# A change to a kernel

A Trainium2 kernel in raw Bass. Each change is traced through the code before it is run; then its result is given, and at the end why.

## The inputs

From the reference program:

~~~python
kernel_name = 'mk_prb_d1_jaxref_r4_c800f6'
_drawn_inputs = setup_inputs
def setup_inputs(seed: int=0):
    np.random.seed(seed)
    _w = jnp.asarray
    def _L0_attn_setup():
        import jax, jax.numpy as jnp
        import numpy as np
        B, S, D = (2, 512, 256)
        N_HEADS, N_KV_HEADS = (16, 4)
        HEAD_DIM = D // N_HEADS
        KV_GROUPS = N_HEADS // N_KV_HEADS
        ROPE_BASE = 10000.0
        def _apply_rope(t, cos, sin):
            t1, t2 = jnp.split(t, 2, axis=-1)
            return jnp.concatenate([t1 * cos - t2 * sin, t1 * sin + t2 * cos], axis=-1)
        key = jax.random.key(seed)
        ks = jax.random.split(key, 5)
        s = 0.02
        return {'x': jax.random.normal(ks[0], (B, S, D), dtype=jnp.float32), 'wq': jax.random.normal(ks[1], (D, D), dtype=jnp.float32) * s, 'wk': jax.random.normal(ks[2], (D, N_KV_HEADS * HEAD_DIM), dtype=jnp.float32) * s, 'wv': jax.random.normal(ks[3], (D, N_KV_HEADS * HEAD_DIM), dtype=jnp.float32) * s, 'wo': jax.random.normal(ks[4], (D, D), dtype=jnp.float32) * s}
    _L0_attn_in = _L0_attn_setup()
    def _L0_ffn_setup():
        import jax, jax.numpy as jnp
        import numpy as np
        B, N, D = (4, 512, 256)
        SPARSITY = 0.01
        key = jax.random.key(seed)
        k1, k2, k3 = jax.random.split(key, 3)
        x = jax.random.normal(k1, (B, N, D), dtype=jnp.float32)
        spatial = jax.random.normal(k2, (D, D), dtype=jnp.float32) * 0.02
        freq = jnp.fft.fft(spatial, axis=-1)
        k = int(D * SPARSITY)
        mag = jnp.abs(freq)
        kth = jax.lax.top_k(mag, k)[0][:, -1:]
        w_sparse = jnp.where(mag >= kth, freq, 0.0 + 0j)
        bias = jax.random.normal(k3, (D,), dtype=jnp.float32) * 0.01
        return {'x': x, 'w_freq_real': jnp.real(w_sparse).astype(jnp.float32), 'w_freq_imag': jnp.imag(w_sparse).astype(jnp.float32), 'bias': bias}
    _L0_ffn_in = _L0_ffn_setup()
    _d = {'L0_attn_x': _L0_attn_in['x'], 'L0_attn_wq': _L0_attn_in['wq'], 'L0_attn_wk': _L0_attn_in['wk'], 'L0_attn_wv': _L0_attn_in['wv'], 'L0_attn_wo': _L0_attn_in['wo'], 'L0_ffn_w_freq_real': _L0_ffn_in['w_freq_real'], 'L0_ffn_w_freq_imag': _L0_ffn_in['w_freq_imag'], 'L0_ffn_bias': _L0_ffn_in['bias']}
    _x0 = _d['L0_attn_x']
    _d['L0_attn_x'] = jax.random.normal(jax.random.fold_in(jax.random.key(seed), 1), (2, 2048, 256), dtype=_x0.dtype)
    del _x0
    return _d
def setup_inputs(seed=0):
    import zlib
    import numpy as np
    out = dict(_drawn_inputs(seed))
    spreads = {}
    factors = {'L0_attn_wq': 8.0,
     'L0_attn_wk': 8.0,
     'L0_attn_wv': 8.0,
     'L0_attn_wo': 8.0,
     'L0_ffn_bias': 27.383}
    for name, (base, spread) in spreads.items():
        noise = np.random.default_rng([zlib.crc32(name.encode()), seed]).standard_normal(out[name].shape)
        drawn = base * np.exp(spread * noise) if base else spread * noise
        out[name] = jnp.asarray(drawn.astype(out[name].dtype))
    for name, factor in factors.items():
        out[name] = (out[name] * factor).astype(out[name].dtype)
    return out
~~~

## The kernel

This version passes the check below. Parts that the changes do not touch are left out, as marked.

~~~python
import concourse.bass as bass
from concourse import mybir
from contextlib import ExitStack
# ... lines 4 to 9 stand in the diff
    P = 128
    NB, SEQ, D = x.shape
    KV = 4
    HD = wk.shape[1] // KV
    NH = D // HD
    R = NH // KV
    HALF = HD // 2
    TILES = SEQ // P
    CH = 512
    CT = CH // P
    NJ = SEQ // CH
    STEPS = NJ * KV
    QK = D + KV * HD
# ... lines 23 to 34 stand in the diff
    PAIRED = 4
    FIRST = 1
# ... lines 37 to 47 stand in the diff
            return ctx.enter_context(nc.sbuf_tensor(name, shape, dt))
        def pb(name, shape, dt):
            return ctx.enter_context(nc.psum_tensor(name, shape, dt))
# ... lines 51 to 78 stand in the diff
        bias_r = sb("bias_r", [P, D], fp32)
        bias_c = sb("bias_c", [P, 3, D], bf16)
        bias_p = sb("bias_p", [P, D], bf16)
# ... lines 82 to 90 stand in the diff
        stat = sb("stat", [P, NB * TILES, 2], fp32)
        var = sb("var", [P, NB * TILES], fp32)
        std = sb("std", [P, NB * TILES], fp32)
        rstd = sb("rstd", [P, NB * TILES], fp32)
        tmp = sb("tmp", [P, NB * TILES], fp32)
# ... lines 96 to 118 stand in the diff
        def step_of(b, j, g):
            return b * STEPS + 4 * j + g
        def n_in_batch(j, g):
            return 4 * j + g
        def banks_before(b, j, g):
            return b * KV * sum(BANKS) + KV * sum(BANKS[:j]) + g * BANKS[j]
        def slots(engine, b, one):
            for j in range(NJ):
                low = 1 if j == 0 else 0
                high = KV - 1 if j == NJ - 1 else KV
                if low:
                    one(j, 0)
                with engine.Fori(low, high) as g:
# ... lines 132 to 140 stand in the diff
                part = [j * i + f for f in range(j)]
                part.insert(j // 2, TILES + i)
                for u in part:
                    diag = u - TILES if u >= TILES else None
                    count = R if diag is None else USES[j][diag]
                    banks += count
# ... lines 147 to 154 stand in the diff
                order += full[taken:upto] + [use]
                taken = upto
            return order
        A_USES = [(n, m, len(a_uses(n // KV)), use) for n in range(STEPS) for m, use in enumerate(a_uses(n // KV))]
# ... lines 159 to 161 left out
        PRE = 2 * len(a_uses(0))
        FIXED = 0.1
        def a_weight(v):
            heads, i, q = A_USES[v][3]
# ... lines 166 to 177 left out
        at, done, spent = PRE, sum(a_weight(v) for v in range(PRE)), 0.0
# ... lines 179 to 193 left out
        def score_bank(tail, k):
            if tail:
                return psA[:, k % 5 - RING, :] if k % 5 >= RING else psS[:, k % 5, :]
            return psS[:, k % RING, :]
# ... lines 198 to 204 left out
        def _(sp):
            def load_x(b):
                for c in range(NJ):
                    t0 = b * TILES + c * CT
# ... lines 209 to 217 stand in the diff
            sp.dma_start(bias_sb[:, :], bias.rearrange("(a n) -> a n", a=1).broadcast_to([P, D])).then_inc(S["bias_in"], 16)
            load_x(0)
            sp.dma_start(wq_raw, wq.rearrange("(c p) n -> p c n", p=P)).then_inc(S["w_in"], 16)
            sp.dma_start(w_sb[:, :, D:QK], wk.rearrange("(c p) n -> p c n", p=P)).then_inc(S["w_in"], 16)
            sp.dma_start(w_sb[:, :, QK:QKV], wv.rearrange("(c p) n -> p c n", p=P)).then_inc(S["w_in"], 16)
            sp.dma_start(rope_sb[:, :, :, :], rope.rearrange("m (t p) n -> p m t n", p=P)).then_inc(S["w_in"], 16)
            sp.dma_start(wo_sb[:, :, :], wo.rearrange("(c p) n -> p c n", p=P)).then_inc(S["w_in"], 16)
            for c in range(NJ):
# ... lines 226 to 232 stand in the diff
                    cc = b * NJ + c
                    sp.wait_ge(S["partsT_ready"], (cc + 1) * CT + CREDIT)
                    sp.dma_start(scratch[cc].rearrange("(k p) s -> p k s", p=P), pT[:, c % 2]).then_inc(S["parts_stored"], 16)
                    if c == NJ - 1:
# ... lines 237 to 250 stand in the diff
                    sp.dma_start(out_v[:, bass.ds(b * TILES + j * CT, CT), :], x_sb[:, bass.ds(b * TILES + j * CT, CT), :]).then_inc(S["out_stored"], 16)
            sp.wait_ge(S["out_stored"], NB * NJ * 16)
# ... lines 253 to 276 stand in the diff
                with pool.Fori(0, PAIRS // 2) as kk:
                    for u in range(2):
                        p = b * PAIRS + kk * 2 + u
                        pool.wait_ge(S["qk_ready"], 2 * p + 2 + CREDIT)
                        pool.wait_ge(S["rot_ready"], p + FIRST)
                        for e in range(2):
                            cos = rope_sb[:, 0, bass.ds(kk * 4 + u * 2 + e, 1), :].rearrange("p t n -> p t n").broadcast_to([P, 2 * QK // HD, HALF])
                            nc.gpsimd.tensor_tensor(rc[:, e, :].rearrange("p (h n) -> p h n", n=HALF),
# ... lines 285 to 292 left out
                            nc.gpsimd.tensor_tensor(xt, xt, ffn_sb[:, u, e, :], ALU.add).then_inc(S["base_ready"], 1)
                def one(j, g):
                    for u, (_, s0, _, banks, diag) in enumerate(units(j)):
# ... lines 296 to 298 left out
                        pool.sem_inc(S["unit_seen"], 1)
                        blk = prob[:, u % 2, :, s0:s0 + P]
                        nc.gpsimd.affine_select(out=blk, in_=blk, compare_op=ALU.is_ge, fill=0.0, base=0,
                                                pattern=[[0, R], [1, P]], channel_multiplier=-1).then_inc(S["diag_masked"], 1)
                slots(pool, b, one)
        @block.scalar
        def _(act):
            act.sem_inc(S["xnT_ready"], CREDIT)
            act.sem_inc(S["qk_ready"], CREDIT)
            act.sem_inc(S["v_ready"], CREDIT)
            act.sem_inc(S["ffn_copied"], CREDIT)
            act.sem_inc(S["partsT_ready"], CREDIT)
# ... lines 311 to 321 left out
            for c in range(KC):
                act.wait_ge(S["m_acc"], c + 1)
                nc.scalar.activation(w_sb[:, c, QKV:QKV + D], psS[:, c, 0:D], ACT.Copy).then_inc(S["m_copied"], 1)
            with act.Fori(0, NB) as b:
                def body(kb, u, do_x, do_qk, do_t):
                    if do_x:
# ... lines 328 to 334 stand in the diff
                        t = kb * 2 + 2 * (u - 1)
                        act.wait_ge(S["parts_ready"], p + 1)
                        for e in range(2):
                            act.wait_ge(S["qkv_ready"], 2 * p + e + 1)
                            nc.scalar.activation(v_sb[:, t + e:t + e + 1, :, 0:HD].rearrange("p o g d -> p (o g) d"),
                                                 psA[:, 2 * e, QK:QKV].rearrange("p (g d) -> p g d", g=KV), ACT.Copy).then_inc(S["v_ready"], 1)
                            nc.scalar.activation(qk_sb[:, par, e, :], psA[:, 2 * e, 0:QK], ACT.Copy).then_inc(S["qk_ready"], 1)
                            act.wait_ge(S["base_ready"], 2 * p - 2 + PAIRED)
                            act.wait_ge(S["ffn_ready"], 2 * p + e + 1 + PAIRED)
                            nc.scalar.activation(ffn_sb[:, par, e, :], psA[:, 2 * e + 1, 0:D], ACT.Copy).then_inc(S["ffn_copied"], 1)
                    if do_t:
                        p = b * PAIRS + kb + u - 3
# ... lines 347 to 357 stand in the diff
                    act.wait_ge(S["pv_done"], unit + CREDIT)
                    nc.scalar.activation(oraw[:, bass.ds(n, 1), :].rearrange("p o s -> p (o s)"), psO[:, :], ACT.Copy).then_inc(S["o_copied"], 1)
                def one(j, g):
                    tail = isinstance(g, int) and 4 * j + g == STEPS - 1
                    first = 4 * quads_before(b, j, g)
                    for u, (_, s0, count, banks, _) in enumerate(units(j)):
                        hp = R // count
                        w = CH - s0
                        act.wait_ge(S["pv_done"], first + u + 1)
# ... lines 367 to 373 stand in the diff
                            copy_sums(4 * j + g - 1, first)
                act.wait_ge(S["parts_stored"], ((b + 1) * NJ + CREDIT) * 16)
                slots(act, b, one)
                copy_sums(STEPS - 1, (b + 1) * 4 * QUADS)
                act.wait_ge(S["var_ready"], b + 2)
                nc.scalar.activation(std[:, TILES:2 * TILES], var[:, TILES:2 * TILES], ACT.Sqrt).then_inc(S["std_ready"], 1)
                def onT(j, i):
# ... lines 381 to 383 left out
                    nc.scalar.activation(o_nT[:, i % 2, :], psS[:, i % 2, 0:D], ACT.Copy).then_inc(S["onT_ready"], 1)
                with act.Fori(0, NJ) as j:
                    for i in range(CT):
                        onT(j, i)
        @block.vector
        def _(dve):
            dve.sem_inc(S["parts_ready"], CREDIT)
# ... lines 391 to 397 stand in the diff
            def moments(batch, done):
                bt = slice(batch * TILES, (batch + 1) * TILES)
                for t in range(batch * TILES, (batch + 1) * TILES):
                    if t % CT == 0:
                        dve.wait_ge(x_in[t // CT % NJ], (batch + 1) * 16)
                    nc.vector.bn_stats(bn[:, t, :], x_sb[:, t, :]).then_inc(S["bn_ready"], 1)
                dve.wait_ge(S["bn_ready"], (done + 1) * TILES)
                dve.sem_inc(S["stats_seen"], 1)
# ... lines 406 to 408 left out
                dve.sem_inc(S["stats_seen"], 1)
# ... lines 410 to 413 left out
                dve.sem_inc(S["stats_seen"], 1)
# ... lines 415 to 420 left out
                dve.sem_inc(S["stats_seen"], 1)
# ... lines 422 to 427 left out
            for k in range(3):
                nc.vector.tensor_copy(bias_c[:, k, :], left[:, :]).then_inc(S["bias_step"], 1)
                dve.wait_ge(S["bias_step"], 2 * k + 2)
                nc.vector.tensor_tensor(bias_r[:, :], left[:, :], bias_c[:, k, :], ALU.subtract).then_inc(S["bias_step"], 1)
                dve.wait_ge(S["bias_step"], 2 * k + 3)
                left = bias_r
                nc.vector.tensor_copy(bias_p[32 * k:32 * k + 1, :], bias_c[32 * k:32 * k + 1, k, :]).then_inc(S["bias_ready"], 1)
# ... lines 435 to 443 stand in the diff
                dve.sem_inc(S["stats_seen"], 1)
                def body(kb, u, do_n, do_r):
                    p = b * PAIRS + kb + u
# ... lines 447 to 459 left out
                    par = (u - 3) % 2
                    halves = lambda t: t.rearrange("p e (h m n) -> p e h m n", m=2, n=HALF)
                    dve.wait_ge(S["qk_ready"], 2 * q + 2 + CREDIT)
                    dve.wait_ge(S["rot_half"], q + FIRST)
                    for e in range(2):
                        sin = rope_sb[:, 1, bass.ds(kb * 2 + 2 * (u - 3) + e, 1), :].broadcast_to([P, QK // HD, HALF])
                        nc.vector.tensor_tensor(halves(rs)[:, e, :, 0, :], halves(qk_sb[:, par])[:, e, :, 1, :], sin, ALU.mult).then_inc(S["sin_ready"], 1)
                    if do_n:
# ... lines 468 to 474 stand in the diff
                    if do_n:
                        normalise(1)
# ... lines 477 to 491 stand in the diff
                with dve.Fori(0, (PAIRS - 4) // 2) as kk:
                    for u in range(2):
                        body(kk * 2, u + 4, True, True)
                for u in range(3):
                    body(PAIRS, u, False, True)
                def reduce(v):
                    n, m, count, (heads, i, q) = A_USES[v]
                    two = 2 * (v % 2)
                    if m == 0:
                        dve.wait_ge(S["smax_ready"], b * STEPS + n + FIRST)
                    dve.wait_ge(S["a_scores"], b * ALL + v + 1)
# ... lines 503 to 520 stand in the diff
                def shift(nl, n):
                    dve.wait_ge(S["spart2_ready"], n + FIRST)
# ... lines 523 to 534 stand in the diff
                for n in range(STEPS):
                    for u in range(4 * (n // KV + 1)):
                        while v < plan[n][u]:
# ... lines 538 to 540 left out
                dve.wait_ge(S["base_ready"], (b + 1) * TILES + PAIRED)
# ... lines 542 to 552 left out
                def add(j, i):
# ... lines 554 to 572 left out
        def _(pe):
            mm = nc.tensor.matmul
            pe.sem_inc(S["xn_transposed"], CREDIT)
            pe.sem_inc(S["ffn_ready"], PAIRED)
            pe.sem_inc(S["parts_transposed"], PAIRED)
            pe.sem_inc(S["pv_done"], CREDIT)
# ... lines 579 to 583 left out
            for m, terms in enumerate((((0, C), (1, SN)), ((1, C), (2, SN)))):
                for c in range(KC):
                    for k, (w, f) in enumerate(terms):
                        for d in range(KC):
                            last = mm(psA[:, 2 * m + c, 0:D], wf[:, w, d, c * P:(c + 1) * P], dft_sb[:, f, d, :],
                                      start=(k == 0 and d == 0), stop=(k == 1 and d == KC - 1))
                    last.then_inc(S["t_acc"], 1)
            pe.wait_ge(S["t_copied"], 4)
            for c in range(KC):
                for m, f in enumerate((C, SN)):
                    for d in range(KC):
                        last = mm(psS[:, c, 0:D], tT[:, m, d, c * P:(c + 1) * P], dft_sb[:, f, d, :],
# ... lines 596 to 604 stand in the diff
                    if do_x:
                        p = b * PAIRS + kb + u
                        pe.wait_ge(S["xn_ready"], 2 * p + 2 + FIRST)
# ... lines 608 to 614 stand in the diff
                        par = (u - 1) % 2
                        pe.wait_ge(S["xnT_ready"], p + 1 + CREDIT)
                        for e in range(2):
                            pe.wait_ge(S["qk_ready"], 2 * p + e + 1)
                            pe.wait_ge(S["v_ready"], 2 * p + e + 1)
                            for c in range(KC):
                                last = mm(psA[:, 2 * e, 0:QKV], xnT[:, par, e, c * P:(c + 1) * P], w_sb[:, c, 0:QKV], start=(c == 0), stop=(c == KC - 1))
                            last.then_inc(S["qkv_ready"], 1)
                            pe.wait_ge(S["ffn_copied"], 2 * p + e + 1)
                            mm(psA[:, 2 * e + 1, 0:D], ones[:, :], bias_p[:, :], start=True, stop=False)
                            for c in range(KC):
                                last = mm(psA[:, 2 * e + 1, 0:D], xnT[:, par, e, c * P:(c + 1) * P], w_sb[:, c, QKV:QKV + D], start=False, stop=(c == KC - 1))
                            last.then_inc(S["ffn_ready"], 1)
                    if do_t:
# ... lines 629 to 653 stand in the diff
                        pe.wait_ge(S["out_ready"], b * TILES + CREDIT)
                    body(k - k % 4, k % 4, k < PAIRS, 1 <= k <= PAIRS, k >= 3)
                    if k == PAIRS:
                        for name in ("qk_ready", "v_ready", "ffn_copied"):
# ... lines 658 to 663 left out
                def pv(j, g, u):
                    n = step_of(b, j, g)
                    tile, s0, _, banks, diag = units(j)[u]
# ... lines 667 to 672 left out
                    for r in range(R):
                        last = mm(psO[32 * r:32 * r + VW, s0:CH], v_sb[:, tile, g, :], prob[:, u % 2, r, s0:CH],
                                  start=(u == 0), stop=(u == 4 * j + 3), tile_position=(0, 32 * r))
                    last.then_inc(S["pv_done"], 1)
                def one(j, g):
                    n = step_of(b, j, g)
                    nl = n_in_batch(j, g)
# ... lines 680 to 686 stand in the diff
                        start = v
                        for k in range(count):
                            bank = banks - count + k
                            if not tail or bank < RING:
                                pe.wait_ge(S["probs_ready"], before + bank + 1)
                            elif bank < 5:
                                pe.wait_ge(S["a_reduced"], (b + 1) * ALL + CREDIT)
# ... lines 694 to 701 stand in the diff
                                if u > 0:
                                    pv(j, g, u - 1)
                                elif nl > 0:
                                    pv(*((j, g - 1, 4 * j + 3) if g > 0 else (j - 1, KV - 1, 4 * j - 1)))
                            for _ in range(early(plan[nl][u] - start, k)):
# ... lines 707 to 716 left out
                def tr_o(j, i):
                    t = b * TILES + 4 * j + i
                    pe.wait_ge(S["o_normed"], t + 1)
                    for g in range(KV):
                        last = nc.tensor.transpose(psA[:, i % 2, g * P:(g + 1) * P],
                                                   oraw[:, 4 * j + g, i * P:(i + 1) * P], ident[:, :])
                    last.then_inc(S["o_transposed"], 1)
                def tr_n(j, i):
# ... lines 725 to 727 left out
                    for c in range(KC):
                        last = nc.tensor.transpose(psS[:, i % 2, c * P:(c + 1) * P], o_n[:, i % 2, c * P:(c + 1) * P], ident[:, :])
                    last.then_inc(S["on_transposed"], 1)
                def project(j, i):
# ... lines 732 to 734 left out
                    for c in range(KC):
                        last = mm(psA[:, 2 + i % 2, 0:D], o_nT[:, i % 2, c * P:(c + 1) * P], wo_sb[:, c, :], start=(c == 0), stop=(c == KC - 1))
# ... lines 737 to 755 left out
        args.append(nc.dram_tensor(name, a.shape, _mybir.dt.from_np(a.dtype), kind="ExternalInput").ap())
# ... lines 757 to 768 left out
~~~

## The check

Each version is built for the chip and then run in the instruction-level simulator with its race detector on. The run must end, and the outputs must be finite and agree with the reference within bounds. A version can fail by a data race, a semaphore race, a deadlock, NaN or inf, wrong values, a read of memory that it has not written, or a refusal by the build. The simulator fills memory that was never written with NaN and refuses most reads of bytes that still belong to an earlier tile. The race detector takes semaphore waits and drains, with what follows from them, as order. Queue order serves between TensorE's matmuls and transposes, except in the row-tile case below; on another engine it does not order a compute instruction's write after an earlier compute instruction's read, whatever the distance. It also counts as data races, when nothing orders them, two engines on one PSUM bank and 32-partition quadrant, reads included; two matmuls from different row tiles of one tiling mode into one bank and quadrant; and two Pool instructions in which different Q7 cores both read or both write the same 16 partitions, the cores being counted from each operand's start partition. A wait on an engine's compute instruction covers its earlier compute instructions. Most reads of SBUF or PSUM bytes last written under another tensor's name are refused, padding included.

## Change 1, to the kernel above

~~~diff
--- before.py
+++ after.py
@@ -4,6 +4,7 @@
 def attention_fourier_block(nc, x, wq, wk, wv, wo, w_re, w_im, bias, dft, rope, out):
     fp32 = mybir.dt.float32
     bf16 = mybir.dt.bfloat16
+    f32r = mybir.dt.float32r
     ALU = mybir.AluOpType
     ACT = mybir.ActivationFunctionType
     AX = mybir.AxisListType
@@ -23,12 +24,16 @@
     QKV = QK + KV * HD
     KC = D // P
     PAIRS = TILES // 2
-    ROWS = 3 * 2 * HD
+    ROWS = 3 * HD
     SHIFT = 2
-    PARTS = 1024
+    HALF_K = 64
+    NP = 2
+    PARTS = NP * QK
     BLK = PARTS // P
+    QSLOTS = 2
+    BY_TILE = (0, 2, 1, 3)
     VW = 32
-    LOADS = 12
+    LOADS = 6
     NEG = -1.0e30
     EPS = 1e-5
     CREDIT = 2
@@ -37,11 +42,11 @@
     LOADED = 16
     QUADS = KV * NJ * (NJ + 1) // 2
     RING = 3
-    USES = ((4, 4, 2, 2), (4, 4, 2, 1), (4, 4, 4, 1), (4, 4, 2, 2))
+    USES = ((4, 4, 2, 2), (4, 4, 4, 2), (4, 4, 4, 4), (4, 4, 2, 2))
     BANKS = [16 * j + sum(USES[j]) for j in range(NJ)]
     x_v = x.rearrange("b (t p) d -> p (b t) d", p=P)
     out_v = out.rearrange("b (t p) d -> p (b t) d", p=P)
-    scratch = nc.dram_tensor("parts_scratch", [NB * NJ, PARTS, CH], bf16, kind="Internal").ap()
+    scratch = nc.dram_tensor("parts_scratch", [NB * NJ, PARTS, CH], fp32, kind="Internal").ap()
     ctx = ExitStack()
     with ctx:
         def sb(name, shape, dt):
@@ -51,28 +56,27 @@
         def sem(name):
             return ctx.enter_context(nc.semaphore(name))
         x_sb = sb("x_sb", [P, NB * TILES, D], fp32)
-        q_st = sb("q_st", [P, STEPS, R, CH], bf16)
-        k_st = sb("k_st", [P, KV, SEQ], bf16)
+        q_st = sb("q_st", [P, QSLOTS * KV, 2, CH], f32r)
+        k_st = sb("k_st", [P, KV, SEQ], f32r)
         v_sb = sb("v_sb", [P, TILES, KV, VW], fp32)
         share = sb("share", [P, 12288], fp32)
         prob = share[:, 0:4096].rearrange("p (u r s) -> p u r s", u=2, r=R)
         oraw = share[:, 4096:12288].rearrange("p (n s) -> p n s", n=STEPS)
-        pT = share[:, 0:4096].bitcast(bf16).rearrange("p (c k s) -> p c k s", c=2, k=BLK)
+        pT = share[:, 0:2 * BLK * CH].rearrange("p (c k s) -> p c k s", c=2, k=BLK)
         W2 = 2 * QK
-        qk_sb = share[:, 4096:4096 + 2 * W2].rearrange("p (u e n) -> p u e n", u=2, e=2)
-        rc = share[:, 5376:5376 + W2].rearrange("p (e n) -> p e n", e=2)
-        rs = share[:, 6016:6016 + W2].rearrange("p (e n) -> p e n", e=2)
-        rot = share[:, 6656:6656 + W2].rearrange("p (e n) -> p e n", e=2)
-        rest = share[:, 7296:7296 + W2].rearrange("p (e n) -> p e n", e=2)
-        ffn_sb = share[:, 7936:7936 + 4 * D].rearrange("p (u e n) -> p u e n", u=2, e=2)
+        qk_sb = share[:, 5120:5120 + 2 * W2].rearrange("p (u e n) -> p u e n", u=2, e=2)
+        rc = share[:, 6400:6400 + W2].rearrange("p (e n) -> p e n", e=2)
+        rs = share[:, 7040:7040 + W2].rearrange("p (e n) -> p e n", e=2)
+        rot = share[:, 7680:7680 + W2].rearrange("p (e n) -> p e n", e=2)
+        ffn_sb = share[:, 8320:8320 + 4 * D].rearrange("p (u e n) -> p u e n", u=2, e=2)
         NT = 2
         dft_sb = share[:, 0:NT * 512].rearrange("p (m c n) -> p m c n", m=NT, c=KC)
         wf = share[:, 4096:4096 + 1536].rearrange("p (m c n) -> p m c n", m=3, c=KC)
         wq_raw = share[:, 5632:6144].rearrange("p (c n) -> p c n", c=KC)
-        tT = share[:, 9216:9216 + 1024].rearrange("p (m c n) -> p m c n", m=2, c=KC)
+        tT = share[:, 9600:9600 + 1024].rearrange("p (m c n) -> p m c n", m=2, c=KC)
         xn = sb("xn", [P, 2, 2, D], fp32)
         xnT = sb("xnT", [P, 2, 2, D], fp32)
-        parts = sb("parts", [P, 2, 2, PARTS], bf16)
+        parts = sb("parts", [P, 2, 2, PARTS], f32r)
         w_sb = sb("w_sb", [P, KC, QKV + D], fp32)
         wo_sb = sb("wo_sb", [P, KC, D], fp32)
         bias_sb = sb("bias_sb", [P, D], fp32)
@@ -82,9 +86,8 @@
         ones = sb("ones", [P, P], bf16)
         rope_sb = sb("rope_sb", [P, 2, TILES, HALF], fp32)
         ident = sb("ident", [P, P], fp32)
-        identb = sb("identb", [P, P], bf16)
-        mask = sb("mask", [P, CH], fp32)
-        maskb = sb("maskb", [P, P], bf16)
+        mask_l = sb("mask_l", [P, 2, P], bf16)
+        mask_r = sb("mask_r", [P, 2, HALF_K], bf16)
         o_n = sb("o_n", [P, 2, D], fp32)
         o_nT = sb("o_nT", [P, 2, D], fp32)
         bn = sb("bn", [P, NB * TILES, 6], fp32)
@@ -96,23 +99,23 @@
         tmp2 = sb("tmp2", [P, NB * TILES], fp32)
         pmax = sb("pmax", [P, R, CT, NJ], fp32)
         smax = sb("smax", [P, R * CT], fp32)
-        spart = sb("spart", [P, SHIFT, R * CT], bf16)
-        spartT = sb("spartT", [P, SHIFT * R * CT], bf16)
+        spart = sb("spart", [P, 2, SHIFT, R * CT // 2], f32r)
+        spartT = sb("spartT", [P, SHIFT * R * CT], fp32)
         rl = sb("rl", [P, NH], fp32)
         psA = pb("psA", [P, 4, 512], fp32)
         psS = pb("psS", [P, RING, 512], fp32)
         psO = pb("psO", [P, 512], fp32)
-        ps_parts = [psO[:, :].bitcast(bf16), psS[:, 2, :].bitcast(bf16)]
+        ps_parts = [psO[:, :], psS[:, 2, :]]
         S = {n: sem(n) for n in (
             "w_in", "bias_in", "table_in", "const_ready", "ones_ready", "negated", "wq_scaled", "t_acc", "t_copied", "m_acc", "m_copied",
             "bn_ready", "stat_ready", "var_ready", "std_ready", "newton",
             "xn_ready", "xn_transposed", "xnT_ready", "qkv_ready", "ffn_ready", "qk_ready", "v_ready",
-            "ffn_copied", "base_ready", "bias_step", "bias_ready", "cos_ready", "sin_ready", "rot_ready", "part1_ready", "rest_ready",
-            "part2_ready", "rot_half", "parts_ready", "parts_transposed", "partsT_ready", "parts_stored", "stacks_in",
+            "ffn_copied", "base_ready", "bias_step", "bias_ready", "cos_ready", "sin_ready", "rot_ready", "part1_ready",
+            "rot_half", "parts_ready", "parts_transposed", "partsT_ready", "parts_stored", "q_in", "k_in",
             "a_scores", "a_reduced", "smax_ready", "spart1_ready", "spart2_ready", "spartT_ready", "shift_in",
             "scores_ready", "probs_ready", "diag_masked", "pv_done", "o_copied",
             "o_transposed", "rl_ready", "o_normed", "on_transposed", "onT_ready", "wo_done", "out_ready", "out_stored",
-            "unit_seen", "stats_seen", "scores_seen")}
+            "unit_seen", "stats_seen")}
         x_in = [sem(f"x_in{c}") for c in range(NJ)]
         def quads_before(b, j, g):
             return b * QUADS + 2 * j * (j + 1) + g * (j + 1)
@@ -132,9 +135,8 @@
                     one(j, g)
                 if high < KV:
                     one(j, KV - 1)
-        PE_MASKS = 2 * KV
         def on_pe(n, q):
-            return q == n // KV and n < PE_MASKS
+            return q == n // KV
         def units(j):
             found, banks = [], 0
             for i in range(CT):
@@ -147,8 +149,8 @@
                     found.append((u if diag is None else CT * j + diag, 0 if diag is None else diag * P, count, banks, diag))
             return found
         def a_uses(j):
-            full = [((2 * h, 2 * h + 1), i, q) for q in range(j) for i in range(CT) for h in range(2)]
-            diag = [(range(R), 0, j), (range(R), 1, j)] + [((2 * h, 2 * h + 1), i, j) for i in (2, 3) for h in range(2)]
+            full = [((h, h + 2), i, q) for q in range(j) for i in range(CT) for h in range(2)]
+            diag = [(range(R), 0, j), (range(R), 1, j)] + [((h, h + 2), i, j) for i in (2, 3) for h in range(2)]
             order, taken = [], 0
             for k, use in enumerate(diag):
                 upto = (k + 1) * len(full) // len(diag)
@@ -209,9 +211,18 @@
                     sp.dma_start(x_sb[:, t0:t0 + CT, :], x_v[:, t0:t0 + CT, :]).then_inc(x_in[c], 16)
             def load_shift(b, n):
                 sp.wait_ge(S["spartT_ready"], b * STEPS + n + 1 + FIRST)
-                rows = q_st[ROWS:ROWS + SHIFT, n, :, :].rearrange("o r (i k s) -> o (r i) k s", i=CT, k=CT)
-                for k in range(CT):
-                    sp.dma_start(rows[:, :, k, :], spartT[32 * k:32 * (k + 1), :]).then_inc(S["shift_in"], 16)
+                for t in range(2):
+                    rows = q_st[t * HALF_K + ROWS:t * HALF_K + ROWS + SHIFT, n % (QSLOTS * KV), :, :].bitcast(fp32)
+                    rows = rows.rearrange("o r (i k s) -> o (r i) k s", i=CT, k=CT)
+                    for k in range(CT):
+                        sp.dma_start(rows[:, :, k, :], spartT[32 * k + 16 * t:32 * k + 16 * (t + 1), :]).then_inc(S["shift_in"], 16)
+            def load_q(b, c):
+                for t in range(2):
+                    for row, part in enumerate((0, 0, 1)):
+                        src = scratch[b * NJ + c, part * QK + t * P:part * QK + (t + 1) * P, :]
+                        slot = c % QSLOTS * KV
+                        sp.dma_start(q_st[t * HALF_K + row * HD:t * HALF_K + (row + 1) * HD, slot:slot + KV, :, :].rearrange("d g r s -> d (g r) s").bitcast(fp32),
+                                     src.rearrange("(h d) s -> d h s", d=HD)).then_inc(S["q_in"], 16)
             sp.dma_start(dft_sb, dft.rearrange("m (c p) n -> p m c n", p=P)).then_inc(S["table_in"], 16)
             sp.dma_start(wf[:, 0], w_re.rearrange("(c p) n -> p c n", p=P)).then_inc(S["table_in"], 16)
             sp.dma_start(wf[:, 1], w_im.rearrange("(c p) n -> p c n", p=P)).then_inc(S["table_in"], 16)
@@ -226,7 +237,8 @@
                 sp.wait_ge(x_in[c], 16)
             load_x(1)
             sp.sem_inc(S["parts_stored"], CREDIT * 16)
-            sp.sem_inc(S["stacks_in"], LOADED)
+            sp.sem_inc(S["q_in"], LOADED)
+            sp.sem_inc(S["k_in"], LOADED)
             sp.sem_inc(S["shift_in"], LOADED)
             with sp.Fori(0, NB) as b:
                 for c in range(NJ):
@@ -237,14 +249,19 @@
                         load_shift(b, 0)
                     sp.wait_ge(S["parts_stored"], (cc + 1 + CREDIT) * 16)
                     sp.wait_ge(S["pv_done"], b * 4 * QUADS + CREDIT)
-                    sp.wait_ge(S["stacks_in"], cc * 16 * LOADS + LOADED)
-                    for row, part in enumerate((0, 0, 1, 1, 0, 2)):
-                        sp.dma_start(q_st[row * HD:(row + 1) * HD, c * KV:(c + 1) * KV, :, :].rearrange("d g r s -> d (g r) s"),
-                                     scratch[cc, part * QK:part * QK + D, :].rearrange("(h d) s -> d h s", h=NH)).then_inc(S["stacks_in"], 16)
-                    for row, part in enumerate((0, 1, 0, 1, 2, 0)):
-                        sp.dma_start(k_st[row * HD:(row + 1) * HD, :, c * CH:(c + 1) * CH],
-                                     scratch[cc, part * QK + D:(part + 1) * QK, :].rearrange("(g d) s -> d g s", g=KV)).then_inc(S["stacks_in"], 16)
-                with sp.Fori(1, STEPS) as n:
+                    sp.wait_ge(S["k_in"], cc * 16 * LOADS + LOADED)
+                    if c < QSLOTS:
+                        load_q(b, c)
+                    for t in range(2):
+                        for row, part in enumerate((0, 1, 0)):
+                            sp.dma_start(k_st[t * HALF_K + row * HD:t * HALF_K + (row + 1) * HD, :, c * CH:(c + 1) * CH].bitcast(fp32),
+                                         scratch[cc, part * QK + D:(part + 1) * QK, :].rearrange("(g d) s -> d g s", g=KV)).then_inc(S["k_in"], 16)
+                for n in range(1, STEPS):
+                    if n in (6, 10):
+                        c = n // KV + 1
+                        sp.wait_ge(S["pv_done"], b * 4 * QUADS + 4 * quads_before(0, c - 1, 0) + CREDIT)
+                        sp.wait_ge(S["q_in"], (b * NJ + c) * 16 * LOADS + LOADED)
+                        load_q(b, c)
                     load_shift(b, n)
                 with sp.Fori(0, NJ) as j:
                     sp.wait_ge(S["out_ready"], b * TILES + j * CT + CT + CREDIT)
@@ -253,24 +270,35 @@
         @block.gpsimd
         def _(pool):
             nc.gpsimd.memset(ident[:, :], 0.0).then_inc(S["const_ready"], 1)
-            nc.gpsimd.memset(identb[:, :], 0.0).then_inc(S["const_ready"], 1)
-            nc.gpsimd.memset(maskb[:, :], 0.0).then_inc(S["const_ready"], 1)
-            nc.gpsimd.memset(mask[:, :], 0.0).then_inc(S["const_ready"], 1)
+            nc.gpsimd.memset(mask_l[:, :, :], 0.0).then_inc(S["const_ready"], 1)
+            nc.gpsimd.memset(mask_r[:, :, :], 0.0).then_inc(S["const_ready"], 1)
             nc.gpsimd.memset(v_sb[:, :, :, :], 0.0).then_inc(S["const_ready"], 1)
             nc.gpsimd.memset(ones[:, :], 1.0).then_inc(S["const_ready"], 1)
-            nc.gpsimd.memset(parts[:, :, :, 3 * QK:PARTS], 0.0).then_inc(S["const_ready"], 1)
+            pool.wait_ge(S["const_ready"], 5)
+            nc.gpsimd.affine_select(out=ident[:, :], in_=ident[:, :], compare_op=ALU.not_equal, fill=1.0, base=0,
+                                    pattern=[[-1, P]], channel_multiplier=1).then_inc(S["const_ready"], 1)
+            def half(t):
+                return slice(t * HALF_K, (t + 1) * HALF_K)
+            nc.gpsimd.memset(v_sb[:, :, :, HD:HD + 1], 1.0).then_inc(S["const_ready"], 1)
             pool.wait_ge(S["const_ready"], 7)
-            for m in (ident, identb):
-                nc.gpsimd.affine_select(out=m[:, :], in_=m[:, :], compare_op=ALU.not_equal, fill=1.0, base=0,
+            for t in range(2):
+                done = 7 + 6 * t
+                nc.gpsimd.affine_select(out=mask_l[half(t), 0, :], in_=mask_l[half(t), 0, :], compare_op=ALU.not_equal, fill=1.0, base=0,
                                         pattern=[[-1, P]], channel_multiplier=1).then_inc(S["const_ready"], 1)
-            nc.gpsimd.affine_select(out=mask[:, :], in_=mask[:, :], compare_op=ALU.is_ge, fill=NEG, base=CH - P,
-                                    pattern=[[-1, CH]], channel_multiplier=1).then_inc(S["const_ready"], 1)
-            nc.gpsimd.affine_select(out=maskb[:, :], in_=maskb[:, :], compare_op=ALU.is_ge, fill=NEG, base=0,
-                                    pattern=[[-1, P]], channel_multiplier=1).then_inc(S["const_ready"], 1)
-            nc.gpsimd.memset(v_sb[:, :, :, HD:HD + 1], 1.0).then_inc(S["const_ready"], 1)
-            pool.wait_ge(S["const_ready"], 12)
-            nc.gpsimd.memset(k_st[ROWS:ROWS + SHIFT, :, :], -1.0).then_inc(S["ones_ready"], 1)
-            pool.wait_ge(S["ones_ready"], 1)
+                nc.gpsimd.affine_select(out=mask_l[half(t), 1, 0:P - 1], in_=mask_l[half(t), 1, 0:P - 1], compare_op=ALU.not_equal, fill=1.0, base=HALF_K,
+                                        pattern=[[-1, P - 1]], channel_multiplier=1).then_inc(S["const_ready"], 1)
+                for h in range(2):
+                    nc.gpsimd.affine_select(out=mask_r[half(t), h, :], in_=mask_r[half(t), h, :], compare_op=ALU.is_ge, fill=NEG, base=0,
+                                            pattern=[[-1, HALF_K]], channel_multiplier=1).then_inc(S["const_ready"], 1)
+                pool.wait_ge(S["const_ready"], done + 4)
+                nc.gpsimd.affine_select(out=mask_l[half(t), 1, 0:HALF_K], in_=mask_l[half(t), 1, 0:HALF_K], compare_op=ALU.not_equal, fill=1.0, base=-(HALF_K - 1),
+                                        pattern=[[0, HALF_K]], channel_multiplier=1).then_inc(S["const_ready"], 1)
+                nc.gpsimd.affine_select(out=mask_r[half(t), 1, :], in_=mask_r[half(t), 1, :], compare_op=ALU.not_equal, fill=NEG, base=-(HALF_K - 1),
+                                        pattern=[[0, HALF_K]], channel_multiplier=1).then_inc(S["const_ready"], 1)
+                pool.wait_ge(S["const_ready"], done + 6)
+            for t in range(2):
+                nc.gpsimd.memset(k_st[t * HALF_K + 32:(t + 1) * HALF_K, :, :].bitcast(fp32), -1.0).then_inc(S["ones_ready"], 1)
+                pool.wait_ge(S["ones_ready"], t + 1)
             pool.sem_inc(S["base_ready"], PAIRED)
             pool.wait_ge(S["w_in"], 80)
             with pool.Fori(0, NB) as b:
@@ -328,7 +356,7 @@
                         p = b * PAIRS + kb + u
                         act.wait_ge(S["xn_transposed"], p + 1 + CREDIT)
                         act.wait_ge(S["ffn_ready"], 2 * p - 2 + PAIRED)
-                        nc.scalar.activation(xnT[:, u % 2, :, :], psS[:, 0:2, 0:D], ACT.Copy).then_inc(S["xnT_ready"], 1)
+                        nc.scalar.activation(xnT[:, u % 2, :, :].rearrange("p e n -> p (e n)"), psS[:, 0, :], ACT.Copy).then_inc(S["xnT_ready"], 1)
                     if do_qk:
                         p = b * PAIRS + kb + u - 1
                         par = (u - 1) % 2
@@ -347,11 +375,12 @@
                         lp = u - 3
                         ch = (lp // 2) % 2
                         act.wait_ge(S["parts_stored"], 16 * (b * NJ) + 8 * kb + 16 * (lp // 2 + 1))
+                        act.wait_ge(S["parts_transposed"], 2 * p + 2 + PAIRED)
+                        i = 2 * lp % CT
                         for e in range(2):
-                            act.wait_ge(S["parts_transposed"], 2 * p + e + 1 + PAIRED)
-                            i = (2 * lp + e) % CT
-                            nc.scalar.activation(pT[:, ch, :, i * P:(i + 1) * P],
-                                                 ps_parts[e].rearrange("p (k s) -> p k s", k=BLK), ACT.Copy).then_inc(S["partsT_ready"], 1)
+                            nc.scalar.activation(pT[:, ch, 0:4, (i + e) * P:(i + e + 1) * P],
+                                                 ps_parts[e].rearrange("p (k s) -> p k s", k=4), ACT.Copy)
+                        nc.scalar.activation(pT[:, ch, 4, i * P:(i + 2) * P], psS[:, 1, 0:2 * P], ACT.Copy).then_inc(S["partsT_ready"], 2)
                 for k in range(PAIRS + 3):
                     body(k - k % 4, k % 4, k < PAIRS, 1 <= k <= PAIRS, k >= 3)
                 def copy_sums(n, unit):
@@ -367,7 +396,8 @@
                         for k in range(count):
                             bank = banks - count + k
                             act.wait_ge(S["scores_ready"], banks_before(b, j, g) + bank + 1)
-                            nc.scalar.activation(prob[:, u % 2, k * hp:(k + 1) * hp, s0:CH],
+                            r0 = BY_TILE[k] if hp == 1 else k * hp
+                            nc.scalar.activation(prob[:, u % 2, r0:r0 + hp, s0:CH],
                                                  score_bank(tail, bank)[:, 0:hp * w].rearrange("p (h s) -> p h s", h=hp),
                                                  ACT.Exp).then_inc(S["probs_ready"], 1)
                         if u == 0 and not (isinstance(g, int) and 4 * j + g == 0):
@@ -391,7 +421,7 @@
             dve.sem_inc(S["a_reduced"], CREDIT)
             dve.sem_inc(S["o_normed"], CREDIT)
             dve.sem_inc(S["out_ready"], CREDIT)
-            for name in ("xn_ready", "rot_ready", "rot_half", "rest_ready", "spart1_ready", "spart2_ready", "spartT_ready", "smax_ready"):
+            for name in ("xn_ready", "rot_ready", "rot_half", "spart1_ready", "spart2_ready", "spartT_ready", "smax_ready"):
                 dve.sem_inc(S[name], FIRST)
             dve.wait_ge(S["table_in"], 48)
             nc.vector.tensor_scalar(wf[:, 2], wf[:, 0], -1.0, None, ALU.mult).then_inc(S["negated"], 1)
@@ -435,9 +465,10 @@
             moments(0, 0)
             dve.wait_ge(S["w_in"], 80)
             for c in range(KC):
-                nc.vector.tensor_scalar(w_sb[:, c, 0:D].rearrange("p (g r d) -> p g r d", g=KV, r=R),
-                                        wq_raw[:, c, :].rearrange("p (r g d) -> p g r d", g=KV, r=R),
-                                        float(HD) ** -0.5, None, ALU.mult).then_inc(S["wq_scaled"], 1)
+                for t in range(2):
+                    nc.vector.tensor_scalar(w_sb[:, c, t * P:(t + 1) * P].rearrange("p (g r d) -> p g r d", g=KV, r=2),
+                                            wq_raw[:, c, t * P:(t + 1) * P].rearrange("p (r g d) -> p g r d", g=KV, r=2),
+                                            float(HD) ** -0.5, None, ALU.mult).then_inc(S["wq_scaled"], 1)
             newton(0, 0)
             with dve.Fori(0, NB) as b:
                 dve.wait_ge(S["newton"], 5 * (b + 1))
@@ -468,7 +499,7 @@
                         normalise(0)
                     dve.wait_ge(S["sin_ready"], 2 * q + 2)
                     dve.wait_ge(S["cos_ready"], 4 * q + 4)
-                    dve.wait_ge(S["rest_ready"], q + FIRST)
+                    dve.wait_ge(S["parts_ready"], q + CREDIT)
                     flat = lambda t: t.rearrange("p e (h m n) -> p (e h) m n", m=2, n=HALF)
                     nc.vector.tensor_tensor(flat(rot)[:, :, 0, :], flat(rc)[:, :, 0, :], flat(rs)[:, :, 0, :], ALU.subtract).then_inc(S["rot_half"], 1)
                     nc.vector.tensor_tensor(flat(rot)[:, :, 1, :], flat(rc)[:, :, 1, :], flat(rs)[:, :, 1, :], ALU.add).then_inc(S["rot_ready"], 1)
@@ -477,15 +508,10 @@
                     dve.wait_ge(S["rot_half"], q + 1 + FIRST)
                     dve.wait_ge(S["rot_ready"], q + 1 + FIRST)
                     dve.wait_ge(S["parts_transposed"], 2 * q - 2 + PAIRED)
-                    part = [parts[:, par, :, k * QK:(k + 1) * QK] for k in range(3)]
+                    part = [parts[:, par, :, k * QK:(k + 1) * QK] for k in range(NP)]
                     nc.vector.tensor_copy(part[0], rot).then_inc(S["part1_ready"], 1)
                     dve.wait_ge(S["part1_ready"], q + 1)
-                    dve.wait_ge(S["parts_ready"], q + CREDIT)
-                    nc.vector.tensor_tensor(rest, rot, part[0], ALU.subtract).then_inc(S["rest_ready"], 1)
-                    dve.wait_ge(S["rest_ready"], q + 1 + FIRST)
-                    nc.vector.tensor_copy(part[1], rest).then_inc(S["part2_ready"], 1)
-                    dve.wait_ge(S["part2_ready"], q + 1)
-                    nc.vector.tensor_tensor(part[2], rest, part[1], ALU.subtract).then_inc(S["parts_ready"], 1)
+                    nc.vector.tensor_tensor(part[1], rot, part[0].bitcast(fp32), ALU.subtract).then_inc(S["parts_ready"], 1)
                 for u in range(3):
                     body(0, u, True, False)
                 body(0, 3, True, True)
@@ -503,18 +529,12 @@
                     w = (i + 1) * P
                     per = len(heads) // 2
                     if on_pe(n, q):
-                        nc.vector.reduce_max(pmax[:, heads[0]:heads[-1] + 1, i, q].rearrange("p (o h) -> p o h", h=per),
+                        heads_max = pmax[:, heads[0]:heads[-1] + 1:heads[1] - heads[0], i, q].rearrange("p (o h) -> p o h", h=per)
+                        nc.vector.reduce_max(heads_max,
                                              psA[:, two:two + 2, 0:per * w].rearrange("p o (h s) -> p o h s", h=per),
                                              AX.X).then_inc(S["a_reduced"], 1)
-                    elif q == n // KV:
-                        dve.sem_inc(S["scores_seen"], 1)
-                        for k, r in enumerate(heads):
-                            scores = psA[:, two + k // per, (k % per) * w:(k % per + 1) * w]
-                            last = nc.vector.tensor_tensor_reduce(scores, scores, mask[:, CH - w:CH], 1.0, NEG,
-                                                                  ALU.add, ALU.max, pmax[:, r, i, q:q + 1])
-                        last.then_inc(S["a_reduced"], 1)
                     else:
-                        nc.vector.reduce_max(pmax[:, heads[0]:heads[0] + 2, i, q], psA[:, two:two + 2, :], AX.X).then_inc(S["a_reduced"], 1)
+                        nc.vector.reduce_max(pmax[:, heads[0]:heads[0] + 3:2, i, q], psA[:, two:two + 2, :], AX.X).then_inc(S["a_reduced"], 1)
                     if m == count - 1:
                         dve.wait_ge(S["a_reduced"], b * ALL + v + 1 + CREDIT)
                         shift(n, b * STEPS + n)
@@ -523,12 +543,13 @@
                     nc.vector.reduce_max(smax[:, :], pmax[:, :, :, 0:nl // KV + 1].rearrange("p r i q -> p (r i) q"), AX.X).then_inc(S["smax_ready"], 1)
                     dve.wait_ge(S["smax_ready"], n + 1 + FIRST)
                     dve.wait_ge(S["spartT_ready"], n + FIRST)
-                    nc.vector.tensor_copy(spart[:, 0, :], smax[:, :]).then_inc(S["spart1_ready"], 1)
+                    halves = smax[:, :].rearrange("p (t x) -> p t x", t=2)
+                    nc.vector.tensor_copy(spart[:, :, 0, :], halves).then_inc(S["spart1_ready"], 1)
                     dve.wait_ge(S["spart1_ready"], n + 1 + FIRST)
-                    nc.vector.tensor_tensor(spart[:, 1, :], smax[:, :], spart[:, 0, :], ALU.subtract).then_inc(S["spart2_ready"], 1)
+                    nc.vector.tensor_tensor(spart[:, :, 1, :], halves, spart[:, :, 0, :].bitcast(fp32), ALU.subtract).then_inc(S["spart2_ready"], 1)
                     dve.wait_ge(S["spart2_ready"], n + 1 + FIRST)
-                    dve.wait_ge(S["shift_in"], n * 16 * CT + LOADED)
-                    nc.vector.transpose(spartT[:, :], spart[:, :, :].rearrange("p k c -> p (k c)")).then_inc(S["spartT_ready"], 1)
+                    dve.wait_ge(S["shift_in"], n * 16 * 2 * CT + LOADED)
+                    nc.vector.transpose(spartT[:, :], spart[:, :, :, :].bitcast(fp32).rearrange("p t k c -> p (t k c)")).then_inc(S["spartT_ready"], 1)
                 for v in range(PRE):
                     reduce(v)
                 v = PRE
@@ -596,9 +617,9 @@
                                   start=(m == 0 and d == 0), stop=(m == 1 and d == KC - 1))
                 last.then_inc(S["m_acc"], 1)
             pe.wait_ge(S["m_copied"], 2)
-            pe.wait_ge(S["const_ready"], 12)
-            pe.wait_ge(S["ones_ready"], 1)
-            pe.wait_ge(S["wq_scaled"], 2)
+            pe.wait_ge(S["const_ready"], 19)
+            pe.wait_ge(S["ones_ready"], 2)
+            pe.wait_ge(S["wq_scaled"], 4)
             pe.wait_ge(S["bias_ready"], 3)
             with pe.Fori(0, NB) as b:
                 def body(kb, u, do_x, do_qkv, do_t):
@@ -608,7 +629,7 @@
                         pe.wait_ge(S["xnT_ready"], p + CREDIT)
                         for e in range(2):
                             for c in range(KC):
-                                last = nc.tensor.transpose(psS[:, e, c * P:(c + 1) * P], xn[:, u % 2, e, c * P:(c + 1) * P], ident[:, :])
+                                last = nc.tensor.transpose(psS[:, 0, e * D + c * P:e * D + (c + 1) * P], xn[:, u % 2, e, c * P:(c + 1) * P], ident[:, :])
                         last.then_inc(S["xn_transposed"], 1)
                     if do_qkv:
                         p = b * PAIRS + kb + u - 1
@@ -629,25 +650,31 @@
                         p = b * PAIRS + kb + u - 3
                         par = (u - 3) % 2
                         pe.wait_ge(S["parts_ready"], p + 1 + CREDIT)
+                        pe.wait_ge(S["partsT_ready"], 2 * p + CREDIT)
                         for e in range(2):
-                            pe.wait_ge(S["partsT_ready"], 2 * p + e + 1)
                             for k in range(BLK):
-                                last = nc.tensor.transpose(ps_parts[e][:, k * P:(k + 1) * P], parts[:, par, e, k * P:(k + 1) * P], identb[:, :])
-                            last.then_inc(S["parts_transposed"], 1)
+                                to = ps_parts[e][:, k * P:(k + 1) * P] if k < 4 else psS[:, 1, e * P:(e + 1) * P]
+                                last = nc.tensor.transpose(to, parts[:, par, e, k * P:(k + 1) * P].bitcast(fp32), ident[:, :])
+                        last.then_inc(S["parts_transposed"], 2)
                 def a_scores(v):
                     n, m, _, (heads, i, q) = A_USES[v]
                     g = n % KV
                     w = (i + 1) * P if q == n // KV else CH
                     per = len(heads) // 2
                     if g == 0 and m == 0:
-                        pe.wait_ge(S["stacks_in"], (b * NJ + n // KV + 1) * 16 * LOADS + LOADED)
+                        pe.wait_ge(S["q_in"], (b * NJ + n // KV + 1) * 16 * LOADS + LOADED)
+                        pe.wait_ge(S["k_in"], (b * NJ + n // KV + 1) * 16 * LOADS + LOADED)
                     pe.wait_ge(S["a_reduced"], b * ALL + v + 1)
                     for k, r in enumerate(heads):
-                        last = mm(psA[:, 2 * (v % 2) + k // per, (k % per) * w:(k % per + 1) * w], q_st[0:ROWS, n, r, i * P:(i + 1) * P],
-                                  k_st[0:ROWS, g, q * CH:q * CH + w], start=True, stop=not on_pe(n, q))
+                        lo, at = (r // 2) * HALF_K, (k % per) * w
+                        bank = psA[:, 2 * (v % 2) + k // per, :]
+                        last = mm(bank[:, at:at + w], q_st[lo:lo + ROWS, n % (QSLOTS * KV), r % 2, i * P:(i + 1) * P],
+                                  k_st[lo:lo + ROWS, g, q * CH:q * CH + w], start=True, stop=not on_pe(n, q))
                         if on_pe(n, q):
-                            last = mm(psA[:, 2 * (v % 2) + k // per, (k % per) * w + w - P:(k % per + 1) * w], identb[:, :], maskb[:, :],
-                                      start=False, stop=True)
+                            for h in range(2):
+                                to = at + w - P + h * HALF_K
+                                last = mm(bank[:, to:to + HALF_K], mask_l[lo:lo + HALF_K, h, :], mask_r[lo:lo + HALF_K, h, :],
+                                          start=False, stop=h == 1)
                     last.then_inc(S["a_scores"], 1)
                 for k in range(PAIRS + 3):
                     if k == 1:
@@ -680,7 +707,7 @@
                     tail = nl == STEPS - 1
                     v = PRE if nl == 0 else plan[nl - 1][-1]
                     before = banks_before(b, j, g)
-                    pe.wait_ge(S["shift_in"], (n + 1) * 16 * CT + LOADED)
+                    pe.wait_ge(S["shift_in"], (n + 1) * 16 * 2 * CT + LOADED)
                     for u, (tile, s0, count, banks, _) in enumerate(units(j)):
                         hp = R // count
                         w = CH - s0
@@ -694,8 +721,10 @@
                             else:
                                 pe.wait_ge(S["probs_ready"], before + bank - 1)
                             for h in range(hp):
-                                last = mm(score_bank(tail, bank)[:, h * w:(h + 1) * w], k_st[0:ROWS + SHIFT, g, tile * P:(tile + 1) * P],
-                                          q_st[0:ROWS + SHIFT, nl, k * hp + h, s0:CH], start=True, stop=True)
+                                r = BY_TILE[k] if hp == 1 else k * hp + h
+                                lo = (r // 2) * HALF_K
+                                last = mm(score_bank(tail, bank)[:, h * w:(h + 1) * w], k_st[lo:lo + ROWS + SHIFT, g, tile * P:(tile + 1) * P],
+                                          q_st[lo:lo + ROWS + SHIFT, nl % (QSLOTS * KV), r % 2, s0:CH], start=True, stop=True)
                             last.then_inc(S["scores_ready"], 1)
                             masked = units(j)[u - 1][4] is not None if u > 0 else j == 0
                             if k == min(count - 1, PV_LATE if masked or tail else PV_AT):
~~~

### Trace

1. The diff in order.
 - Constants: `ROWS = 48`, `PARTS = 640`, `BLK = 5`, `QSLOTS = 2`, `LOADS = 6`, new `USES`. `scratch` becomes fp32.
 - Buffers: `q_st` shrinks to 8 slots in f32r. `k_st`, `parts` and `spart` become f32r. `share` is re-cut, `rest` goes, and `mask_l`/`mask_r` replace `mask`/`maskb`/`identb`.
 - Semaphores: `stacks_in` splits into `q_in` and `k_in`. `rest_ready`, `part2_ready` and `scores_seen` go.
 - `on_pe` covers every diagonal, and `a_uses` pairs heads (h, h+2).
 - SP: `load_shift` issues 8 DMAs; `load_q` is new and is called at c = 0, 1 and at n = 6, 10.
 - Pool: mask construction, and -1 rows in `k_st`.
 - ACT: `xnT` is read from psS[0], parts from psO, psS[2] and psS[1].
 - DVE: `wq` scaled in halves, two parts, new max and shift.
 - PE: row tiles at partitions 0 and 64.

2. Space: `q_st` goes from 65536 to 32768 B, `k_st` from 16384 to 32768, `parts` from 8192 to 10240. The total falls.

3. `share`: pT is 0:5120, qk_sb 5120:6400, rc to 7040, rs to 7680, rot to 8320, ffn_sb to 9344, tT 9600:10624. None of the pair buffers overlap. pT now reaches oraw steps 0 and 1. ACT writes pT after `parts_transposed`, which follows the PE's earlier `tr_o` reads. ACT writes oraw only after `parts_stored >= ((b+1)*NJ+CREDIT)*16`. Both directions are ordered.

4. Row tiles in one PSUM bank? In `a_scores`, heads (h, h+2) give k=0, lo 0, first bank and k=1, lo 64, second bank. With range(4), `per` is 2: heads 0, 1 (lo 0) share the first bank and heads 2, 3 (lo 64) the second. Each bank always sees one tile, and the mask matmuls use the same `lo`. In the score ring, hp=1 is one head and hp=2 is heads (0,1) or (2,3). hp=4 would mix tiles, but the new `USES` holds no 1. Bank reuse waits on `probs_ready`. The Trainium skill's PSUM page says different row tiles may not access one bank at the same time; these lines keep them apart.

5. Mask values. h=0: `mask_l` is 1 at q=k, `mask_r` is NEG for s>k, so rows q<64 are masked for s>q. h=1: q=k+64 for k=0..62, and k=63 is 1 for q<64 against a row filled with NEG. Row 127 gets nothing, correctly. const_ready: 5, 7, then 13 and 19, which matches PE's 19. Later steps of the chain have their waits.

6. Parts. PE waits `partsT_ready >= 2p+2`, so with credit 2 pair p-1 is fully read. ACT waits `parts_transposed >= 2p+6`, both tiles. The three copies end in one increment of 2; SP's wait of (cc+1)*4+2 still fits. For lp=-3, i=2, and block 4 writes 256:512. xn transposes use psS[0] only, so psS[1] is free. DVE: rot is rewritten only after `parts_ready >= q+2`, the subtract of pair q-1.

7. Head order. w_sb half t is (g r d) from raw (r g d), so head 2t+r of group g sits in tile t at g*2+r. `load_q` lays 8 heads as (g r). q rows hi, hi, lo meet k rows hi, lo, hi. `spart` is (t k x), 16 columns per tile, and `load_shift` takes partitions 32k+16t..+16 into rows 48:50 and 112:114. Count per step is 8*16=128, as both waits use. `k_st` rows 48:50 and 112:114 are -1, with `ones_ready` 2 awaited.

8. Slot reuse of `q_st`. At n=6, SP waits `pv_done` for 16 real units, steps 0..3; at n=10 for 48, steps 0..7. Slots 0..3 and 4..7 are then free, shift rows included. Could PE wait for step 8's A scores before the pv of step 3? PRE is two steps and that pv is issued at step 4; the plan is partly left out, so this rests on unseen lines.

9. `q_in` counts. SP adds LOADED=16. Each `load_q` issues six DMAs of 16, 96 in all. PE waits at group 0 for (b*NJ+0+1)*96+16 = 112. Question: can anything but chunk 0's own six DMAs supply that 112?
 - c=0: `if c < QSLOTS: load_q(b, c)`, six DMAs towards 112, then six k DMAs on `k_in`.
 - c=1: SP waits `partsT_ready >= 10`, then `parts_stored >= 64`, `pv_done >= 2`, `k_in >= 112`. Then `load_q(0, 1)` starts six more increments on `q_in`. No wait on `q_in` stands between.
 - The old `stacks_in >= cc*16*LOADS+LOADED` covered the q and k loads; its successor names only `k_in`.

10. Does another wait imply the missing one? `k_in >= 112` proves chunk 0's k DMAs landed, and these were issued after its q DMAs on SP. The skill's DMA page says completion is not FIFO per issuing engine, and that two DMAs in flight sharing one semaphore can fill each other's counts. `partsT_ready` at 10 comes from ACT pairs 2 and 3, whose chain through PE and DVE has no `q_in` wait in the printed body. `pv_done` likewise says nothing of `q_in`.

11. So at PE's first `q_in >= 112`, five finished q DMAs of chunk 0 plus one of chunk 1 satisfy it equally (16+80+16). The increments of chunk 1 are unordered with that wait. For c=2 and 3 the explicit `q_in >= (b*NJ+c)*96+LOADED` closes the same gap: 208 and 304 in batch 0. For b=1, c=0, PE's waits for 400 in batch 0 precede the `pv_done` that SP awaits. Then b=1, c=1 repeats the open gap against 496. `k_in` is serialised at each c, and `shift_in` by the DVE wait before each transpose.

12. Weighing. Masks, row tiles, layouts, `share` and counts close. The q loads of chunks 0 and 1 share a semaphore without an intervening wait, and PE waits for the intermediate value 112. A stale read of `q_st` would be its data side, but the ambiguous wait comes first. The forecast is a semaphore race on `q_in`. The residual doubt is whether the later k completions are taken to cover the earlier q loads.

Verdict before the run: it fails with a semaphore race (chance of passing: 20 in 100).

### Result

The version passed the check. It also gave the right result on a Trainium2 chip.

## Why change 1 passed

A near version failed with a data race:

~~~text
PsumBankConflict: PSUM bank conflict (core 0): Activation READ(psS) and the earlier PE WRITE(psS) both use PSUM bank 5, partitions 0-31, and nothing orders them: the earlier instruction is PE instruction #80 and engine Activation is only synchronized with PE instructions through #75.
Prior Instruction I-4973 :  PE Matmult out=[dt.float32@psS_set+640:[[1536, 128], [1, 128]]] in=[dt.float32@ident_set:[[128, 128], [1, 128]], dt.float32@parts_set+1152:[[2560, 128], [1, 128]]] start_tensor_calc=True stop_tensor_calc=True is_transpose=True tile_size=(128, 128) tile_position=(0, 0)  update:S[parts_transposed]++1
[cut]
~~~

From that version to this one:

~~~diff
--- before.py
+++ after.py
@@ -376,11 +376,10 @@
                         ch = (lp // 2) % 2
                         act.wait_ge(S["parts_stored"], 16 * (b * NJ) + 8 * kb + 16 * (lp // 2 + 1))
+                        act.wait_ge(S["parts_transposed"], 2 * p + 2 + PAIRED)
+                        i = 2 * lp % CT
                         for e in range(2):
-                            act.wait_ge(S["parts_transposed"], 2 * p + e + 1 + PAIRED)
-                            i = (2 * lp + e) % CT
-                            nc.scalar.activation(pT[:, ch, 0:4, i * P:(i + 1) * P],
+                            nc.scalar.activation(pT[:, ch, 0:4, (i + e) * P:(i + e + 1) * P],
                                                  ps_parts[e].rearrange("p (k s) -> p k s", k=4), ACT.Copy)
-                            nc.scalar.activation(pT[:, ch, 4, i * P:(i + 1) * P],
-                                                 psS[:, 1, e * P:(e + 1) * P], ACT.Copy).then_inc(S["partsT_ready"], 1)
+                        nc.scalar.activation(pT[:, ch, 4, i * P:(i + 2) * P], psS[:, 1, 0:2 * P], ACT.Copy).then_inc(S["partsT_ready"], 2)
                 for k in range(PAIRS + 3):
                     body(k - k % 4, k % 4, k < PAIRS, 1 <= k <= PAIRS, k >= 3)
@@ -652,10 +651,10 @@
                         par = (u - 3) % 2
                         pe.wait_ge(S["parts_ready"], p + 1 + CREDIT)
+                        pe.wait_ge(S["partsT_ready"], 2 * p + CREDIT)
                         for e in range(2):
-                            pe.wait_ge(S["partsT_ready"], 2 * p + e + 1)
                             for k in range(BLK):
                                 to = ps_parts[e][:, k * P:(k + 1) * P] if k < 4 else psS[:, 1, e * P:(e + 1) * P]
                                 last = nc.tensor.transpose(to, parts[:, par, e, k * P:(k + 1) * P].bitcast(fp32), ident[:, :])
-                            last.then_inc(S["parts_transposed"], 1)
+                        last.then_inc(S["parts_transposed"], 2)
                 def a_scores(v):
                     n, m, _, (heads, i, q) = A_USES[v]
~~~

The tightest new place is `psS[:, 1, :]`, bank 5, which holds block 4 of both tiles of a pair. ACT waits `act.wait_ge(S["parts_transposed"], 2 * p + 2 + PAIRED)`, and PE raises it by 2 only after the last transpose of e = 1. In return PE waits `partsT_ready >= 2 * p + CREDIT` before its first transpose, and ACT raises that by 2 after its third copy.

The near version handed over per tile: after e = 0, ACT read columns 0:128 of bank 5 while PE wrote 128:256. Its message fits exactly. `psS_set+640` is 512 + 128, and #75 to #80 spans the five transposes of e = 1. The reader is likely the e = 0 copy of block 4. The PSUM page gives the rule: bank and quadrant decide, not columns.

Elsewhere, row tiles are kept apart in each bank because `USES` has no 1, A scores pair (h, h + 2), and bank reuse waits on `probs_ready` or `a_reduced`.

The `q_in` wait of 112 passes, likely because SP awaits `k_in >= 112` before `load_q(0, 1)`. The skill's DMA page says that each SDMA engine's increment lands only after that engine's earlier writes, and the q DMAs of chunk 0 were issued before its k DMAs, both on 16 engines. The skill's DMA page denies that completion is FIFO per issuing engine, but its case is a later k = 1 DMA behind a k = 16 one, so checker and page need not differ here.

The trace in hindsight. Steps 9 to 11 went wrong as a forecast: "No wait on `q_in` stands between" is true, but the finding needed the checker to ignore the order that `k_in` brings. The printed `sp.wait_ge(S["k_in"], cc * 16 * LOADS + LOADED)`, with q issued before k on SP, together with the DMA page's strongly ordered increment and 16 engines for both loads, pointed to a pass. Step 10 took the DMA page's not-FIFO rule without its strongly ordered increment, and step 12 left exactly that as residual doubt instead of settling it.

The sums 112, 208, 304, 400 and 496 hold. One correct chip run does not prove this order on the chip, and no run isolates it. Step 6 had the deciding PSUM facts, `2p+6` and one increment of 2, but never said that both tiles share bank 5, nor ranked it as the riskiest access.

To carry over. When a change packs outputs of two tiles into one PSUM bank, check that the handover in both directions covers the whole bank, not one tile's columns. When it splits a DMA semaphore, judge separately whether the remaining wait orders the other loads for the checker and on the chip.
